# A change to a kernel

A Trainium2 kernel in Tile for eight cores. Each change is traced through the code before it is run; then its result is given, and at the end why.

## The inputs

From the reference program:

~~~python
kernel_name = 'mk_flamingo_gated_d1_seqx_r4_c52141'
~~~

The reference program's inputs, by name, type and shape, before any split over the cores:

~~~text
x: bfloat16 [8, 256, 512]
ctx_512: bfloat16 [8, 256, 128]
g_xattn: bfloat16 [1]
g_ffn: bfloat16 [1]
L0_ffn_gate_w: bfloat16 [1408, 512]
L0_ffn_up_w: bfloat16 [1408, 512]
L0_ffn_down_w: bfloat16 [512, 1408]
L0_ffn_gate_s: bfloat16 [1408]
L0_ffn_up_s: bfloat16 [1408]
L0_ffn_down_s: bfloat16 [512]
~~~

## The kernel

This version passes the check below.

~~~python
import concourse.bass as bass
from concourse import mybir
from concourse.libnrt import (
    PhysicalAddress,
    get_dma_mask_from_physical,
    logical_to_physical_core_id,
)
F32 = mybir.dt.float32
BF16 = mybir.dt.bfloat16
ALU = mybir.AluOpType
AF = mybir.ActivationFunctionType
ENG = mybir.EngineType
BRANCH = (ENG.PE, ENG.Activation, ENG.DVE, ENG.Pool, ENG.SP)
N_CORES = 8
GROUPS = [list(range(N_CORES))]
EPS = 1e-5
NT = 11
K_NORM2 = 170.0
def input_shard_spec():
    cores = ("core_a", "core_b", "hbm")
    return {
        "x": (cores, None, None),
        "ctx_512": (cores, None, None),
    }
def kernel(tc, ins, outs):
    nc = tc.nc
    x, ctx = ins["x"], ins["ctx_512"]
    gw, uw, dw = ins["L0_ffn_gate_w"], ins["L0_ffn_up_w"], ins["L0_ffn_down_w"]
    gs, us, ds = ins["L0_ffn_gate_s"], ins["L0_ffn_up_s"], ins["L0_ffn_down_s"]
    out = outs[0]
    with (
        tc.tile_pool(name="one", bufs=1) as one,
        tc.tile_pool(name="work", bufs=2) as work,
        tc.tile_pool(name="small", bufs=4) as small,
        tc.tile_pool(name="pp", bufs=3) as pp,
        tc.tile_pool(name="psc", bufs=2, space=bass.MemoryType.PSUM) as psc,
        tc.tile_pool(name="pgu", bufs=2, space=bass.MemoryType.PSUM) as pgu,
        tc.tile_pool(name="ppv", bufs=1, space=bass.MemoryType.PSUM) as ppv,
        tc.tile_pool(name="ptr", bufs=1, space=bass.MemoryType.PSUM) as ptr,
    ):
        x_sb = one.tile([128, 2, 512], BF16, name="x_sb")
        ctx_sb = one.tile([128, 2, 8, 16], BF16, name="ctx_sb")
        s_rows = one.tile([2 * NT, 128], BF16, name="s_rows")
        s_col = one.tile([128, 2 * NT], F32, name="s_col")
        h_col = one.tile([128, NT], F32, name="h_col")
        c_col = one.tile([128, NT], F32, name="c_col")
        ds_row = one.tile([128, 512], BF16, name="ds_row")
        ds_tg = one.tile([128, 512], BF16, name="ds_tg")
        g_t = one.tile([128, 4, NT * 128], BF16, name="g_t")
        u_t = one.tile([128, 4, NT * 128], BF16, name="u_t")
        d_t = one.tile([128, NT, 512], BF16, name="d_t")
        d_s = one.tile([128, NT, 512], BF16, name="d_s")
        g_in = one.tile([128, 2], BF16, name="g_in")
        tg_x = one.tile([128, 1], F32, name="tg_x")
        sq = one.tile([128, 16, 16], F32, name="sq")
        norm2 = one.tile([128, 16], F32, name="norm2")
        too_long = one.tile([128, 16], BF16, name="too_long")
        flag = one.tile([1, 1], mybir.dt.int32, name="flag")
        tg = one.tile([128, 2], F32, name="tg")
        ones = one.tile([128, 128], BF16, name="ones")
        ident = one.tile([128, 128], BF16, name="ident")
        neg_half = one.tile([128, 1], F32, name="neg_half")
        v_aug = one.tile([128, 2, 8, 17], BF16, name="v_aug")
        knat = one.tile([128, 2, 4 * 144], BF16, name="knat")
        km = one.tile([128, 4, 2, 128], BF16, name="km")
        recv = [
            one.tile([128, 8, n], BF16, name=f"recv{i}") for i, n in enumerate((512, 256, 256))
        ]
        class LayerNorm:
            def __init__(self, name, chunks):
                self.name, self.chunks = name, chunks
                self.st = small.tile([128, chunks, 6], F32, name=f"st_{name}", tag="st")
            def stats(self, i, src):
                nc.vector.bn_stats(self.st[:, i], src)
            def aggregate(self):
                self.mv = small.tile([128, 2], F32, name=f"mv_{self.name}", tag="mv")
                self.ve = small.tile([128, 1], F32, name=f"ve_{self.name}", tag="ve")
                nc.vector.bn_aggr(self.mv[:], self.st[:])
                nc.vector.tensor_scalar(self.ve[:], self.mv[:, 1:2], EPS, None, ALU.add)
            def rstd(self):
                self.rs = small.tile([128, 1], F32, name=f"rs_{self.name}", tag="rs")
                nc.gpsimd.tensor_tensor(self.rs[:], self.ve[:], neg_half[:], ALU.pow)
            def apply(self, dst, src):
                nc.vector.tensor_scalar(
                    dst, src, self.mv[:, 0:1], self.rs[:, 0:1], ALU.subtract, ALU.mult
                )
        kps, qt = {}, {}
        def keys_transposed(half):
            kps[half] = ptr.tile([128, 2, 2, 128], BF16, name=f"kps{half}", tag="tr")
            for j in range(2):
                for t in range(2):
                    lo = 128 * (2 * half + j)
                    nc.tensor.transpose(kps[half][:, j, t], knat[:, t, lo : lo + 128], ident[:])
        sc_of, p_of, pv_of, x1_of, ln_of = {}, {}, {}, {}, {}
        def unit(i):
            return i // 8, (i % 8) // 2, i % 2
        def scores(i):
            s, j, t = unit(i)
            sc_of[i] = psc.tile([128, 2, 4, 128], F32, name=f"sc{i}", tag="sc")
            for h in range(2):
                rows = slice(64 * h, 64 * (h + 1))
                nc.tensor.matmul(
                    sc_of[i][:, h], lhsT=km[rows, j, t], rhs=qt[s][rows], start=True, stop=True
                )
        def exponent(i):
            p_of[i] = pp.tile([128, 2, 4, 128], BF16, name=f"p{i}", tag="p")
            nc.scalar.activation(p_of[i][:], sc_of[i][:], AF.Exp, scale=0.25)
        def values(i):
            s, j, t = unit(i)
            hb = j // 2
            first = i % 4 == 0
            if first:
                pv_of[s, hb] = ppv.tile([128, 16, 17], F32, name=f"pv{s}{hb}", tag="pv")
            for h in range(2):
                for g in range(4):
                    nc.tensor.matmul(
                        pv_of[s, hb][:, 8 * (j % 2) + 4 * h + g], lhsT=p_of[i][:, h, g],
                        rhs=v_aug[:, t, 2 * j + h], start=first and h == 0 and g == 0,
                        stop=t == 1, skip_group_check=True,
                    )
            if i in (3, 7):
                finalize(s, hb)
        def finalize(s, hb):
            pv = pv_of[s, hb]
            if hb == 0:
                x1_of[s] = one.tile([128, 512], F32, name=f"x1_{s}")
                ln_of[s] = LayerNorm(f"f{s}", 2)
            rec = small.tile([128, 16, 1], F32, name=f"rec{s}{hb}", tag="rec")
            nc.vector.reciprocal(rec[:], pv[:, :, 16:17])
            at = work.tile([128, 16, 16], F32, name=f"at{s}{hb}", tag="at")
            nc.vector.tensor_tensor(
                at[:], pv[:, :, 0:16], rec[:].to_broadcast([128, 16, 16]), ALU.mult
            )
            cols = slice(256 * hb, 256 * (hb + 1))
            nc.vector.scalar_tensor_tensor(
                x1_of[s][:, cols], at[:].rearrange("p h d -> p (h d)"), tg_x[:],
                x_sb[:, s, cols], ALU.mult, ALU.add,
            )
            ln_of[s].stats(hb, x1_of[s][:, cols])
        def subtract_max():
            q_half = one.tile([128, 2, 2, 4, 128], BF16, name="q_half")
            nc.vector.memset(q_half[:], 0.0)
            for s in range(2):
                for h in range(2):
                    rows = slice(64 * h, 64 * (h + 1))
                    nc.vector.tensor_copy(q_half[rows, s, h], qt[s][rows])
            with tc.For_i(0, 4, name="pairs") as j:
                for s, h, g0 in [(s, h, g0) for s in range(2) for h in range(2) for g0 in (0, 2)]:
                    sn = pgu.tile([128, 2, 256], F32, name=f"sn{s}{h}{g0}", tag="gu")
                    for n in range(2):
                        nc.tensor.matmul(
                            sn[:, n], lhsT=q_half[:, s, h, g0 + n],
                            rhs=km[:, bass.ds(j, 1)].rearrange("p c t k -> p (c t k)"),
                            start=True, stop=True,
                        )
                    top = small.tile([128, 2], F32, name=f"top{s}{h}{g0}", tag="top")
                    nc.vector.tensor_reduce(
                        out=top[:], in_=sn[:], axis=mybir.AxisListType.X, op=ALU.max
                    )
                    bias = small.tile([128, 2], F32, name=f"bias{s}{h}{g0}", tag="bias")
                    nc.vector.tensor_scalar(bias[:], top[:], -0.25, None, ALU.mult)
                    pn = work.tile([128, 2, 256], BF16, name=f"pn{s}{h}{g0}", tag="pn")
                    for n in range(2):
                        nc.scalar.activation(
                            pn[:, n], sn[:, n], AF.Exp, bias=bias[:, n : n + 1], scale=0.25
                        )
                    pt_ps = pgu.tile([128, 2, 2, 128], BF16, name=f"pt_ps{s}{h}{g0}", tag="gu")
                    for n in range(2):
                        for t in range(2):
                            nc.tensor.transpose(
                                pt_ps[:, n, t], pn[:, n, 128 * t : 128 * (t + 1)], ident[:]
                            )
                    pt = work.tile([128, 2, 2, 128], BF16, name=f"pt{s}{h}{g0}", tag="pt")
                    nc.vector.tensor_copy(pt[:], pt_ps[:])
                    pv = ptr.tile([128, 2, 17], F32, name=f"pvx{s}{h}{g0}", tag="tr")
                    for n in range(2):
                        for t in range(2):
                            nc.tensor.matmul(
                                pv[:, n], lhsT=pt[:, n, t],
                                rhs=v_aug[:, t, bass.ds(2 * j + h, 1)].rearrange("p c e -> p (c e)"),
                                start=t == 0, stop=t == 1,
                            )
                    rec = small.tile([128, 2, 1], F32, name=f"recx{s}{h}{g0}", tag="recx")
                    nc.vector.reciprocal(rec[:], pv[:, :, 16:17])
                    at = work.tile([128, 2, 16], F32, name=f"atx{s}{h}{g0}", tag="atx")
                    nc.vector.tensor_tensor(
                        at[:], pv[:, :, 0:16], rec[:].to_broadcast([128, 2, 16]), ALU.mult
                    )
                    cols = x_sb[:, s, bass.ds(128 * j + (64 * h + 16 * g0), 32)]
                    nc.vector.scalar_tensor_tensor(
                        cols, at[:].rearrange("p h d -> p (h d)"), tg[:, 0:1], cols,
                        ALU.mult, ALU.add,
                    )
            for i in (12, 13):
                nc.scalar.activation(
                    sc_of[i][:].rearrange("p h g q -> p (h g q)"),
                    x_sb[:].rearrange("p s e -> p (s e)"), AF.Copy, scale=0.0,
                )
            nc.vector.memset(qt[1][:], 0.0)
            nc.vector.memset(tg_x[:], 0.0)
            nc.vector.memset(pv_of[1, 0][:], 1.0)
            for hb in range(2):
                cols = slice(256 * hb, 256 * (hb + 1))
                nc.vector.tensor_copy(x1_of[0][:, cols], x_sb[:, 0, cols])
                ln_of[0].stats(hb, x1_of[0][:, cols])
        zq = {}
        def queries_apply(s):
            zq[s] = work.tile([128, 4, 2, 4, 16], BF16, name=f"zq{s}", tag="zq")
            src = x_sb[:, s].rearrange("p (j h g d) -> p j h g d", j=4, h=2, g=4)
            dst = zq[s][:].rearrange("p g h j d -> p j h g d")
            for h in range(2):
                lns[s].apply(dst[:, :, h], src[:, :, h])
        def queries_transpose(s):
            qt[s] = one.tile([128, 4, 128], BF16, name=f"qt{s}")
            n = 2 if s == 0 else 4
            for g0 in range(0, 4, n):
                ps = pgu.tile([128, n, 128], BF16, name=f"qps{s}{g0}", tag="gu")
                for g in range(n):
                    nc.tensor.transpose(
                        ps[:, g], zq[s][:, g0 + g].rearrange("p h j d -> p (h j d)"), ident[:]
                    )
                if g0:
                    nc.scalar.copy(qt[s][:, g0 : g0 + n], ps[:])
                else:
                    nc.vector.tensor_copy(qt[s][:, g0 : g0 + n], ps[:])
        with tc.manual_schedule():
            nc.sync.dma_start(out=x_sb[:, 0], in_=x[0, 0:128, :])
            nc.scalar.dma_start(
                out=ctx_sb[:], in_=ctx[0].rearrange("(t p) (k d) -> p t k d", p=128, d=16)
            )
            nc.vector.memset(ones[:], 1.0)
            nc.vector.memset(neg_half[:], -0.5)
            nc.sync.dma_start(out=x_sb[:, 1], in_=x[0, 128:256, :])
            warm = small.tile([128, 1], F32, name="warm", tag="warm")
            nc.scalar.activation(warm[:], neg_half[:], AF.Exp)
            for i in range(3):
                lo, hi = 512 * i, min(512 * (i + 1), NT * 128)
                k0, k1 = 4 * i, min(4 * (i + 1), NT)
                nc.sync.dma_start_transpose(
                    out=d_t[:, k0:k1], in_=dw[:, 128 * k0 : 128 * k1]
                )
                for src, dst in ((gw, g_t), (uw, u_t)):
                    nc.sync.dma_start_transpose(out=dst[:, :, lo:hi], in_=src[lo:hi, :])
            nc.gpsimd.affine_select(
                out=ident[:], in_=ones[:], pattern=[[-1, 128]], compare_op=ALU.is_equal,
                fill=0.0, base=0, channel_multiplier=1,
            )
            for i, name in enumerate(("g_xattn", "g_ffn")):
                nc.gpsimd.dma_start(
                    out=g_in[:, i : i + 1],
                    in_=ins[name][:].unsqueeze(0).to_broadcast([128, 1]),
                )
            nc.gpsimd.dma_start(out=ds_row[:], in_=ds[:].unsqueeze(0).to_broadcast([128, 512]))
            for w, src in enumerate((gs, us)):
                nc.gpsimd.dma_start(
                    out=s_rows[NT * w : NT * (w + 1), :],
                    in_=src.rearrange("(k p) -> k p", p=128),
                )
            nc.vector.memset(knat[:], 0.0)
            nc.vector.memset(v_aug[:, :, :, 16:17], 1.0)
            heat = psc.tile([128, 4, 128], F32, name="heat", tag="sc")
            for i in range(6):
                nc.tensor.matmul(
                    heat[:], lhsT=ones[:], rhs=ones[:].unsqueeze(1).to_broadcast([128, 4, 128]),
                    start=True, stop=True,
                )
            lns = [LayerNorm(f"q{s}", 1) for s in range(2)]
            lns[0].stats(0, x_sb[:, 0])
            for h in range(2):
                nc.vector.tensor_copy(
                    knat[:].rearrange("p t (j e) -> p t j e", e=144)[:, :, :, 64 * h : 64 * h + 16],
                    ctx_sb[:].rearrange("p t (j h) d -> p t j h d", h=2)[:, :, :, h],
                )
            lns[0].aggregate()
            lns[0].rstd()
            nc.gpsimd.tensor_copy(v_aug[:, :, :, 0:16], ctx_sb[:])
            keys_transposed(0)
            nc.scalar.copy(km[:, 0:2], kps[0][:])
            queries_apply(0)
            queries_transpose(0)
            scores(0)
            exponent(0)
            scores(1)
            nc.scalar.activation(tg[:], g_in[:], AF.Tanh)
            nc.gpsimd.tensor_copy(tg_x[:], tg[:, 0:1])
            nc.gpsimd.tensor_tensor(
                sq[:], ctx_sb[:].rearrange("p t k d -> p (t k) d"),
                ctx_sb[:].rearrange("p t k d -> p (t k) d"), ALU.mult,
            )
            keys_transposed(1)
            lns[1].stats(0, x_sb[:, 1])
            lns[1].aggregate()
            lns[1].rstd()
            nc.vector.tensor_copy(km[:, 2:4], kps[1][:])
            queries_apply(1)
            nc.gpsimd.tensor_scalar(ds_tg[:], ds_row[:], tg[:, 1:2], None, ALU.mult)
            def scale_down(k0, k1):
                for k in range(k0, k1):
                    nc.gpsimd.tensor_tensor(d_s[:, k], d_t[:, k], ds_tg[:], ALU.mult)
            scale_down(0, 6)
            for i in range(8):
                if i:
                    exponent(i)
                if i == 7:
                    scores(9)
                    values(7)
                    continue
                scores(i + 2)
                values(i)
                if i == 2:
                    queries_transpose(1)
                if i == 4:
                    nc.vector.tensor_reduce(
                        out=norm2[:], in_=sq[:], axis=mybir.AxisListType.X, op=ALU.add
                    )
                    nc.vector.tensor_scalar(too_long[:], norm2[:], K_NORM2, None, ALU.is_gt)
                if i == 6:
                    fl_ps = ptr.tile([1, 16], F32, name="fl_ps", tag="tr")
                    nc.tensor.matmul(
                        fl_ps[:], lhsT=ones[:, 0:1], rhs=too_long[:], start=True, stop=True
                    )
                    nc.vector.tensor_reduce(
                        out=flag[:], in_=fl_ps[:], axis=mybir.AxisListType.X, op=ALU.max
                    )
                if i == 3:
                    s_ps = pgu.tile([128, 2 * NT], BF16, name="s_ps", tag="gu")
                    nc.tensor.transpose(s_ps[:], s_rows[:], ident[0 : 2 * NT, 0 : 2 * NT])
                    nc.vector.tensor_copy(s_col[:], s_ps[:])
                    nc.vector.tensor_scalar(h_col[:], s_col[:, 0:NT], 0.5, None, ALU.mult)
                    nc.vector.tensor_tensor(c_col[:], h_col[:], s_col[:, NT:], ALU.mult)
            def gate_up(w, k, b):
                return (g_t, u_t)[w][:, b, 128 * k : 128 * (k + 1)]
            groups = [(s, k, min(k + 2, NT)) for s in range(2) for k in range(0, NT, 2)]
            gu_of, zt_of, zps_of = {}, {}, {}
            hdn = [one.tile([128, NT, 128], BF16, name=f"hdn{s}") for s in range(2)]
            pieces = []
            def normalize(s):
                ln_of[s].apply_to = work.tile([128, 512], BF16, name=f"zf{s}", tag="z")
                ln_of[s].apply(ln_of[s].apply_to[:], x1_of[s][:])
            def transpose_z(s):
                pool, tag = ((ptr, "tr"), (ppv, "pv"))[s]
                ps = pool.tile([128, 4, 128], BF16, name=f"zps{s}", tag=tag)
                if s not in zt_of:
                    zt_of[s] = one.tile([128, 4, 128], BF16, name=f"zt{s}")
                for b in range(4):
                    nc.tensor.transpose(
                        ps[:, b], ln_of[s].apply_to[:, 128 * b : 128 * (b + 1)], ident[:]
                    )
                nc.vector.tensor_copy(zt_of[s][:], ps[:])
            def multiply(n, only=None, redo=False):
                s, k0, k1 = groups[n]
                pool, tag = ((pgu, "gu"), (psc, "sc"))[n in (4, 5, 8, 9)]
                if only in (None, 0) and not redo:
                    gu_of[n] = pool.tile([128, 2, 2, 128], F32, name=f"gu{n}", tag=tag)
                for k in range(k0, k1) if only is None else (k0 + only,):
                    for w in range(2):
                        for b in range(4):
                            nc.tensor.matmul(
                                gu_of[n][:, w, k - k0], lhsT=gate_up(w, k, b),
                                rhs=zt_of[s][:, b], start=b == 0, stop=b == 3,
                            )
            def gate(n):
                s, k0, k1 = groups[n]
                th = small.tile([128, 2, 128], F32, name=f"th{n}", tag="th")
                for k in range(k0, k1):
                    nc.scalar.activation(
                        th[:, k - k0], gu_of[n][:, 0, k - k0], AF.Tanh, scale=h_col[:, k : k + 1]
                    )
                w = k1 - k0
                nc.vector.scalar_tensor_tensor(
                    th[:, 0:w], th[:, 0:w], 1.0, gu_of[n][:, 0, 0:w], ALU.add, ALU.mult
                )
                for k in range(k0, k1):
                    nc.vector.scalar_tensor_tensor(
                        hdn[s][:, k], th[:, k - k0], c_col[:, k : k + 1],
                        gu_of[n][:, 1, k - k0], ALU.mult, ALU.mult,
                    )
            def project(s, lo, hi):
                pool, tag = (ppv, "pv") if s == 1 and lo == 0 else (ptr, "tr")
                yo = pool.tile([128, hi - lo], F32, name=f"yo{s}{lo}", tag=tag)
                for k in range(NT):
                    nc.tensor.matmul(
                        yo[:], lhsT=hdn[s][:, k], rhs=d_s[:, k, lo:hi],
                        start=k == 0, stop=k == NT - 1,
                    )
                o = one.tile([128, hi - lo], BF16, name=f"o{s}{lo}")
                nc.vector.tensor_tensor(o[:], yo[:], x1_of[s][:, lo:hi], ALU.add)
                pieces.append((s, lo, hi, o))
            ln_of[0].aggregate()
            ln_of[0].rstd()
            scale_down(6, 10)
            normalize(0)
            for i in range(8, 16):
                exponent(i)
                if i >= 13:
                    gate(i - 13)
                if i >= 12:
                    multiply(i - 12)
                if i + 2 < 16:
                    scores(i + 2)
                if i == 9:
                    unsafe = nc.values_load(flag[:], engines=BRANCH, min_val=0, max_val=128)
                if i == 11:
                    transpose_z(0)
                values(i)
                if i == 11:
                    with tc.If(unsafe > 0, name="long_keys"):
                        subtract_max()
                        ln_of[0].aggregate()
                        ln_of[0].rstd()
                        normalize(0)
                        transpose_z(0)
                    finalize(1, 0)
            finalize(1, 1)
            gate(3)
            multiply(4)
            ln_of[1].aggregate()
            ln_of[1].rstd()
            scale_down(10, NT)
            normalize(1)
            multiply(5)
            gate(4)
            transpose_z(1)
            gate(5)
            multiply(6)
            project(0, 0, 512)
            for n in range(6, 12):
                if n + 1 < 12:
                    multiply(n + 1)
                gate(n)
            project(1, 0, 256)
            project(1, 256, 512)
            with tc.collective(
                replica_groups=GROUPS, shared_outs=[r[:] for r in recv], sems=6
            ) as cc:
                for arm in tc.SwitchCoreId([ENG.Pool, ENG.SP, ENG.Activation], n=256):
                    r = arm.logical % N_CORES
                    base = arm.logical - r
                    par = arm.node_id_4
                    me = arm.pa.phys
                    def phys(q):
                        return logical_to_physical_core_id(base + q, par, trn_type="TRN2")
                    ph0 = phys(0)
                    pa0 = PhysicalAddress.from_phys(ph0, node_id=par)
                    groups = ((1, 4), (4, 8))
                    if r == 0:
                        cc.wait_entry_barrier(synchronizes=[t[:] for t in recv])
                    for i, (s, lo, hi, o) in enumerate(pieces):
                        if r:
                            cc.remote_dma(
                                recv[i][:, r], o[:], remote_sem=cc.sems[2 * i + (r >= 4)],
                                pid=pa0.pnc, routing_id=pa0.rid,
                                dma_engine_mask=get_dma_mask_from_physical(me, ph0),
                            )
                            continue
                        dst = out[:, 128 * s : 128 * (s + 1), lo:hi].rearrange("r p e -> p r e")
                        nc.sync.dma_start(out=dst[:, 0], in_=o[:])
                        for j, (r0, r1) in enumerate(groups):
                            total = sum(
                                get_dma_mask_from_physical(phys(q), ph0).bit_count()
                                for q in range(r0, r1)
                            )
                            cc.wait_inc(cc.sems[2 * i + j], total, acquire=[recv[i][:, r0:r1]])
                            queue = nc.scalar if i and j else nc.sync
                            queue.dma_start(out=dst[:, r0:r1], in_=recv[i][:, r0:r1])
~~~

## The check

Each version is built for the chip and then run in the instruction-level simulator with its race detector on. The run must end, and the outputs must be finite and agree with the reference within bounds. A version can fail by a data race, a semaphore race, a deadlock, NaN or inf, wrong values, a read of memory that it has not written, or a refusal by the build. The simulator fills memory that was never written with NaN and refuses most reads of bytes that still belong to an earlier tile. Tile gives a tile its slot at its first write; tiles of one tag take their slots in the order in which the code first writes them, while other ready work may be reordered; a deadlock over slots is found when the kernel is built.

## Change 1, to the kernel above

~~~diff
--- before.py
+++ after.py
@@ -35,8 +35,7 @@
         tc.tile_pool(name="pp", bufs=3) as pp,
         tc.tile_pool(name="psc", bufs=2, space=bass.MemoryType.PSUM) as psc,
         tc.tile_pool(name="pgu", bufs=2, space=bass.MemoryType.PSUM) as pgu,
-        tc.tile_pool(name="ppv", bufs=1, space=bass.MemoryType.PSUM) as ppv,
-        tc.tile_pool(name="ptr", bufs=1, space=bass.MemoryType.PSUM) as ptr,
+        tc.tile_pool(name="pm", bufs=2, space=bass.MemoryType.PSUM) as pm,
     ):
         x_sb = one.tile([128, 2, 512], BF16, name="x_sb")
         ctx_sb = one.tile([128, 2, 8, 16], BF16, name="ctx_sb")
@@ -85,8 +84,19 @@
                     dst, src, self.mv[:, 0:1], self.rs[:, 0:1], ALU.subtract, ALU.mult
                 )
         kps, qt = {}, {}
+        def bank(shape, dtype, name):
+            whole = pm.tile([128, 512 if dtype == F32 else 1024], dtype, name=name, tag="m")
+            n = 1
+            for d in shape[1:]:
+                n *= d
+            flat = whole[0 : shape[0], 0:n]
+            if len(shape) == 2:
+                return flat
+            dims = "abc"[: len(shape) - 1]
+            sizes = {d: e for d, e in zip(dims[1:], shape[2:])}
+            return flat.rearrange(f"p ({' '.join(dims)}) -> p {' '.join(dims)}", **sizes)
         def keys_transposed(half):
-            kps[half] = ptr.tile([128, 2, 2, 128], BF16, name=f"kps{half}", tag="tr")
+            kps[half] = bank([128, 2, 2, 128], BF16, f"kps{half}")
             for j in range(2):
                 for t in range(2):
                     lo = 128 * (2 * half + j)
@@ -107,36 +117,36 @@
             nc.scalar.activation(p_of[i][:], sc_of[i][:], AF.Exp, scale=0.25)
         def values(i):
             s, j, t = unit(i)
-            hb = j // 2
-            first = i % 4 == 0
-            if first:
-                pv_of[s, hb] = ppv.tile([128, 16, 17], F32, name=f"pv{s}{hb}", tag="pv")
+            if t == 0:
+                pv_of[s, j] = bank([128, 8, 17], F32, f"pv{s}{j}")
             for h in range(2):
                 for g in range(4):
                     nc.tensor.matmul(
-                        pv_of[s, hb][:, 8 * (j % 2) + 4 * h + g], lhsT=p_of[i][:, h, g],
-                        rhs=v_aug[:, t, 2 * j + h], start=first and h == 0 and g == 0,
+                        pv_of[s, j][:, 4 * h + g], lhsT=p_of[i][:, h, g],
+                        rhs=v_aug[:, t, j + 4 * h], start=t == 0 and h == 0 and g == 0,
                         stop=t == 1, skip_group_check=True,
                     )
-            if i in (3, 7):
-                finalize(s, hb)
-        def finalize(s, hb):
-            pv = pv_of[s, hb]
-            if hb == 0:
+        def pair(t, j):
+            return t.rearrange("p (h j e) -> p h j e", h=2, j=4)[:, :, j]
+        def finalize(s, j):
+            pv = pv_of[s, j]
+            if j == 0:
                 x1_of[s] = one.tile([128, 512], F32, name=f"x1_{s}")
-                ln_of[s] = LayerNorm(f"f{s}", 2)
-            rec = small.tile([128, 16, 1], F32, name=f"rec{s}{hb}", tag="rec")
+                ln_of[s] = LayerNorm(f"f{s}", 8)
+            rec = small.tile([128, 8, 1], F32, name=f"rec{s}{j}", tag="rec")
             nc.vector.reciprocal(rec[:], pv[:, :, 16:17])
-            at = work.tile([128, 16, 16], F32, name=f"at{s}{hb}", tag="at")
+            at = work.tile([128, 8, 16], F32, name=f"at{s}{j}", tag="at")
             nc.vector.tensor_tensor(
-                at[:], pv[:, :, 0:16], rec[:].to_broadcast([128, 16, 16]), ALU.mult
+                at[:], pv[:, :, 0:16], rec[:].to_broadcast([128, 8, 16]), ALU.mult
             )
-            cols = slice(256 * hb, 256 * (hb + 1))
             nc.vector.scalar_tensor_tensor(
-                x1_of[s][:, cols], at[:].rearrange("p h d -> p (h d)"), tg_x[:],
-                x_sb[:, s, cols], ALU.mult, ALU.add,
+                pair(x1_of[s][:], j), at[:].rearrange("p (h g) d -> p h (g d)", h=2), tg_x[:],
+                pair(x_sb[:, s], j), ALU.mult, ALU.add,
             )
-            ln_of[s].stats(hb, x1_of[s][:, cols])
+            pair_stats(s, j)
+        def pair_stats(s, j):
+            for h in range(2):
+                ln_of[s].stats(2 * j + h, pair(x1_of[s][:], j)[:, h])
         def subtract_max():
             q_half = one.tile([128, 2, 2, 4, 128], BF16, name="q_half")
             nc.vector.memset(q_half[:], 0.0)
@@ -172,12 +182,12 @@
                             )
                     pt = work.tile([128, 2, 2, 128], BF16, name=f"pt{s}{h}{g0}", tag="pt")
                     nc.vector.tensor_copy(pt[:], pt_ps[:])
-                    pv = ptr.tile([128, 2, 17], F32, name=f"pvx{s}{h}{g0}", tag="tr")
+                    pv = bank([128, 2, 17], F32, f"pvx{s}{h}{g0}")
                     for n in range(2):
                         for t in range(2):
                             nc.tensor.matmul(
                                 pv[:, n], lhsT=pt[:, n, t],
-                                rhs=v_aug[:, t, bass.ds(2 * j + h, 1)].rearrange("p c e -> p (c e)"),
+                                rhs=v_aug[:, t, bass.ds(j + 4 * h, 1)].rearrange("p c e -> p (c e)"),
                                 start=t == 0, stop=t == 1,
                             )
                     rec = small.tile([128, 2, 1], F32, name=f"recx{s}{h}{g0}", tag="recx")
@@ -186,30 +196,30 @@
                     nc.vector.tensor_tensor(
                         at[:], pv[:, :, 0:16], rec[:].to_broadcast([128, 2, 16]), ALU.mult
                     )
-                    cols = x_sb[:, s, bass.ds(128 * j + (64 * h + 16 * g0), 32)]
+                    cols = x_sb[:, s, bass.ds(64 * j + (256 * h + 16 * g0), 32)]
                     nc.vector.scalar_tensor_tensor(
                         cols, at[:].rearrange("p h d -> p (h d)"), tg[:, 0:1], cols,
                         ALU.mult, ALU.add,
                     )
-            for i in (12, 13):
+            for i in (11, 12):
                 nc.scalar.activation(
                     sc_of[i][:].rearrange("p h g q -> p (h g q)"),
                     x_sb[:].rearrange("p s e -> p (s e)"), AF.Copy, scale=0.0,
                 )
             nc.vector.memset(qt[1][:], 0.0)
             nc.vector.memset(tg_x[:], 0.0)
-            nc.vector.memset(pv_of[1, 0][:], 1.0)
-            for hb in range(2):
-                cols = slice(256 * hb, 256 * (hb + 1))
-                nc.vector.tensor_copy(x1_of[0][:, cols], x_sb[:, 0, cols])
-                ln_of[0].stats(hb, x1_of[0][:, cols])
+            nc.vector.memset(pv_of[1, 1], 1.0)
+            for s, pairs in ((0, range(4)), (1, range(1))):
+                for j in pairs:
+                    nc.vector.tensor_copy(pair(x1_of[s][:], j), pair(x_sb[:, s], j))
+                    pair_stats(s, j)
         zq = {}
         def queries_apply(s):
-            zq[s] = work.tile([128, 4, 2, 4, 16], BF16, name=f"zq{s}", tag="zq")
-            src = x_sb[:, s].rearrange("p (j h g d) -> p j h g d", j=4, h=2, g=4)
-            dst = zq[s][:].rearrange("p g h j d -> p j h g d")
-            for h in range(2):
-                lns[s].apply(dst[:, :, h], src[:, :, h])
+            zq[s] = work.tile([128, 4, 8, 16], BF16, name=f"zq{s}", tag="zq")
+            src = x_sb[:, s].rearrange("p (c g d) -> p c g d", c=8, g=4)
+            dst = zq[s][:].rearrange("p g c d -> p c g d")
+            for g in (slice(0, 2), slice(2, 4)) if s == 0 else (slice(0, 4),):
+                lns[s].apply(dst[:, :, g], src[:, :, g])
         def queries_transpose(s):
             qt[s] = one.tile([128, 4, 128], BF16, name=f"qt{s}")
             n = 2 if s == 0 else 4
@@ -217,12 +227,9 @@
                 ps = pgu.tile([128, n, 128], BF16, name=f"qps{s}{g0}", tag="gu")
                 for g in range(n):
                     nc.tensor.transpose(
-                        ps[:, g], zq[s][:, g0 + g].rearrange("p h j d -> p (h j d)"), ident[:]
-                    )
-                if g0:
-                    nc.scalar.copy(qt[s][:, g0 : g0 + n], ps[:])
-                else:
-                    nc.vector.tensor_copy(qt[s][:, g0 : g0 + n], ps[:])
+                        ps[:, g], zq[s][:, g0 + g].rearrange("p c d -> p (c d)"), ident[:]
+                    )
+                nc.vector.tensor_copy(qt[s][:, g0 : g0 + n], ps[:])
         with tc.manual_schedule():
             nc.sync.dma_start(out=x_sb[:, 0], in_=x[0, 0:128, :])
             nc.scalar.dma_start(
@@ -269,13 +276,14 @@
             for h in range(2):
                 nc.vector.tensor_copy(
                     knat[:].rearrange("p t (j e) -> p t j e", e=144)[:, :, :, 64 * h : 64 * h + 16],
-                    ctx_sb[:].rearrange("p t (j h) d -> p t j h d", h=2)[:, :, :, h],
+                    ctx_sb[:, :, 4 * h : 4 * h + 4],
                 )
             lns[0].aggregate()
             lns[0].rstd()
             nc.gpsimd.tensor_copy(v_aug[:, :, :, 0:16], ctx_sb[:])
-            keys_transposed(0)
-            nc.scalar.copy(km[:, 0:2], kps[0][:])
+            for half in range(2):
+                keys_transposed(half)
+                nc.scalar.copy(km[:, 2 * half : 2 * half + 2], kps[half])
             queries_apply(0)
             queries_transpose(0)
             scores(0)
@@ -287,69 +295,69 @@
                 sq[:], ctx_sb[:].rearrange("p t k d -> p (t k) d"),
                 ctx_sb[:].rearrange("p t k d -> p (t k) d"), ALU.mult,
             )
-            keys_transposed(1)
             lns[1].stats(0, x_sb[:, 1])
             lns[1].aggregate()
             lns[1].rstd()
-            nc.vector.tensor_copy(km[:, 2:4], kps[1][:])
             queries_apply(1)
             nc.gpsimd.tensor_scalar(ds_tg[:], ds_row[:], tg[:, 1:2], None, ALU.mult)
             def scale_down(k0, k1):
                 for k in range(k0, k1):
                     nc.gpsimd.tensor_tensor(d_s[:, k], d_t[:, k], ds_tg[:], ALU.mult)
-            scale_down(0, 6)
+            scale_down(0, 5)
             for i in range(8):
                 if i:
                     exponent(i)
-                if i == 7:
-                    scores(9)
-                    values(7)
-                    continue
                 scores(i + 2)
                 values(i)
+                if i % 2:
+                    finalize(*unit(i)[:2])
                 if i == 2:
                     queries_transpose(1)
-                if i == 4:
-                    nc.vector.tensor_reduce(
-                        out=norm2[:], in_=sq[:], axis=mybir.AxisListType.X, op=ALU.add
-                    )
-                    nc.vector.tensor_scalar(too_long[:], norm2[:], K_NORM2, None, ALU.is_gt)
-                if i == 6:
-                    fl_ps = ptr.tile([1, 16], F32, name="fl_ps", tag="tr")
-                    nc.tensor.matmul(
-                        fl_ps[:], lhsT=ones[:, 0:1], rhs=too_long[:], start=True, stop=True
-                    )
-                    nc.vector.tensor_reduce(
-                        out=flag[:], in_=fl_ps[:], axis=mybir.AxisListType.X, op=ALU.max
-                    )
                 if i == 3:
                     s_ps = pgu.tile([128, 2 * NT], BF16, name="s_ps", tag="gu")
                     nc.tensor.transpose(s_ps[:], s_rows[:], ident[0 : 2 * NT, 0 : 2 * NT])
                     nc.vector.tensor_copy(s_col[:], s_ps[:])
                     nc.vector.tensor_scalar(h_col[:], s_col[:, 0:NT], 0.5, None, ALU.mult)
                     nc.vector.tensor_tensor(c_col[:], h_col[:], s_col[:, NT:], ALU.mult)
+                if i == 4:
+                    nc.vector.tensor_reduce(
+                        out=norm2[:], in_=sq[:], axis=mybir.AxisListType.X, op=ALU.add
+                    )
+                    nc.vector.tensor_scalar(too_long[:], norm2[:], K_NORM2, None, ALU.is_gt)
+                if i == 6:
+                    fl_ps = pgu.tile([1, 16], F32, name="fl_ps", tag="gu")
+                    nc.tensor.matmul(
+                        fl_ps[:], lhsT=ones[:, 0:1], rhs=too_long[:], start=True, stop=True
+                    )
+                    nc.vector.tensor_reduce(
+                        out=flag[:], in_=fl_ps[:], axis=mybir.AxisListType.X, op=ALU.max
+                    )
             def gate_up(w, k, b):
                 return (g_t, u_t)[w][:, b, 128 * k : 128 * (k + 1)]
             groups = [(s, k, min(k + 2, NT)) for s in range(2) for k in range(0, NT, 2)]
-            gu_of, zt_of, zps_of = {}, {}, {}
+            gu_of, zt_of, zf_of = {}, {}, {}
             hdn = [one.tile([128, NT, 128], BF16, name=f"hdn{s}") for s in range(2)]
             pieces = []
+            halves = [slice(256 * n, 256 * (n + 1)) for n in range(2)]
             def normalize(s):
-                ln_of[s].apply_to = work.tile([128, 512], BF16, name=f"zf{s}", tag="z")
-                ln_of[s].apply(ln_of[s].apply_to[:], x1_of[s][:])
+                zf_of[s] = work.tile([128, 512], BF16, name=f"zf{s}", tag="z")
+                for cols in halves:
+                    ln_of[s].apply(zf_of[s][:, cols], x1_of[s][:, cols])
             def transpose_z(s):
-                pool, tag = ((ptr, "tr"), (ppv, "pv"))[s]
-                ps = pool.tile([128, 4, 128], BF16, name=f"zps{s}", tag=tag)
                 if s not in zt_of:
                     zt_of[s] = one.tile([128, 4, 128], BF16, name=f"zt{s}")
-                for b in range(4):
-                    nc.tensor.transpose(
-                        ps[:, b], ln_of[s].apply_to[:, 128 * b : 128 * (b + 1)], ident[:]
-                    )
-                nc.vector.tensor_copy(zt_of[s][:], ps[:])
+                for n in range(2):
+                    if s == 0:
+                        ps = pgu.tile([128, 2, 128], BF16, name=f"zps{s}{n}", tag="gu")
+                    else:
+                        ps = bank([128, 2, 128], BF16, f"zps{s}{n}")
+                    for b in range(2):
+                        lo = 128 * (2 * n + b)
+                        nc.tensor.transpose(ps[:, b], zf_of[s][:, lo : lo + 128], ident[:])
+                    nc.vector.tensor_copy(zt_of[s][:, 2 * n : 2 * n + 2], ps[:])
             def multiply(n, only=None, redo=False):
                 s, k0, k1 = groups[n]
-                pool, tag = ((pgu, "gu"), (psc, "sc"))[n in (4, 5, 8, 9)]
+                pool, tag = ((pgu, "gu"), (psc, "sc"))[n in (5, 6, 9, 10)]
                 if only in (None, 0) and not redo:
                     gu_of[n] = pool.tile([128, 2, 2, 128], F32, name=f"gu{n}", tag=tag)
                 for k in range(k0, k1) if only is None else (k0 + only,):
@@ -376,49 +384,46 @@
                         gu_of[n][:, 1, k - k0], ALU.mult, ALU.mult,
                     )
             def project(s, lo, hi):
-                pool, tag = (ppv, "pv") if s == 1 and lo == 0 else (ptr, "tr")
-                yo = pool.tile([128, hi - lo], F32, name=f"yo{s}{lo}", tag=tag)
+                yo = bank([128, hi - lo], F32, f"yo{s}{lo}")
                 for k in range(NT):
                     nc.tensor.matmul(
-                        yo[:], lhsT=hdn[s][:, k], rhs=d_s[:, k, lo:hi],
+                        yo, lhsT=hdn[s][:, k], rhs=d_s[:, k, lo:hi],
                         start=k == 0, stop=k == NT - 1,
                     )
                 o = one.tile([128, hi - lo], BF16, name=f"o{s}{lo}")
-                nc.vector.tensor_tensor(o[:], yo[:], x1_of[s][:, lo:hi], ALU.add)
+                nc.vector.tensor_tensor(o[:], yo, x1_of[s][:, lo:hi], ALU.add)
                 pieces.append((s, lo, hi, o))
             ln_of[0].aggregate()
             ln_of[0].rstd()
-            scale_down(6, 10)
+            scale_down(5, 10)
             normalize(0)
             for i in range(8, 16):
                 exponent(i)
                 if i >= 13:
                     gate(i - 13)
-                if i >= 12:
-                    multiply(i - 12)
+                if i >= 11:
+                    multiply(i - 11)
                 if i + 2 < 16:
                     scores(i + 2)
                 if i == 9:
                     unsafe = nc.values_load(flag[:], engines=BRANCH, min_val=0, max_val=128)
-                if i == 11:
+                values(i)
+                if i == 10:
                     transpose_z(0)
-                values(i)
-                if i == 11:
                     with tc.If(unsafe > 0, name="long_keys"):
                         subtract_max()
                         ln_of[0].aggregate()
                         ln_of[0].rstd()
                         normalize(0)
                         transpose_z(0)
-                    finalize(1, 0)
-            finalize(1, 1)
-            gate(3)
-            multiply(4)
+                if i % 2:
+                    finalize(*unit(i)[:2])
             ln_of[1].aggregate()
             ln_of[1].rstd()
             scale_down(10, NT)
+            gate(3)
+            multiply(5)
             normalize(1)
-            multiply(5)
             gate(4)
             transpose_z(1)
             gate(5)
~~~

### Trace

1. Hunks in order.
 - Pools: `ppv` and `ptr` (one bank each) become `pm`, tag "m", bufs=2.
 - `bank()`: a full-bank tile, returned as an AP view.
 - `keys_transposed` uses `bank`.
 - `values`/`finalize` work per pair (s, j), 8 heads of 17, with KV head `j + 4*h` and 8 stats chunks.
 - `subtract_max`: `pvx` in tag "m", new dynamic indices, sc (11, 12), memset of `pv_of[1, 1]`, copies for s=1 pair 0.
 - `queries_apply`/`queries_transpose`: layout (g, c, d).
 - `knat` fill takes `4h:4h+4`; both `km` halves are copied on ScalarE.
 - Main loop: `scale_down(0, 5)`, finalize on odd i, `fl_ps` in "gu".
 - `normalize` and `transpose_z` run in halves; sc-tag groups become 5, 6, 9, 10.
 - `project` uses `bank`. Second loop: If at i=10, `multiply` from i=11, `gate(3)` and `multiply(5)` before `normalize(1)`.

2. PSUM space. `psc` is 2 x 4 KiB = 4 banks. `pgu` is 2 x 2 KiB = 2 banks, and `pm` is 2 x 2 KiB = 2 banks. The total is 8, and the Trainium skill's PSUM page gives 8 banks per partition. It fits exactly.

3. `bank` shapes. [128,2,2,128] BF16: n=512, dims "abc", sizes b=2, c=128. [128,8,17] F32: n=136, b=17. [128,512]: returned flat, one bank. Callers drop `[:]` (`yo`, `kps[half]`, `pv_of[1, 1]`) or index the AP; each is an AP operand. All are legal.

4. Does the new head order agree everywhere? `knat` puts head 4h+j at column 144j+64h. The slice for pair j starts at 128j, so the head lands on row 64h+16j. For j=3: 432-384=48 and 496-384=112. Block 2 ends at 288+64+16=368, below 384, so no stray head enters. `zq` puts head c at column 16c; with c=4h+j that is 64h+16j, the same row. `scores` contracts rows 64h..64h+63, where `km` is nonzero only at that head. V is `v_aug[:, t, j + 4 * h]`. Output columns are 64(j+4h)+16g = 256h+64j+16g, and `pair` with (h j e), e=64, selects just those. `at` as "p h (g d)" is [128,2,64], equal to the pair view. Weights still see natural column order. Consistent.

5. Stats: `2 * j + h` runs 0..7, 64 columns each, so all 512 are covered by 8 equal chunks before `aggregate`. For s=0 the last is `finalize(0, 3)` at i=7; for s=1 it is i=15. Every `st` entry has a writer.

6. Accumulation in `pv`. `start` is true only for t=0, h=0, g=0. By the skill's PSUM page this clears the bank's bits, so the other seven t=0 groups overwrite and the t=1 ones add. Each pv owns a bank, so no other tile's start can clear it midway.

7. Slots of "m": kps0, kps1, pv00, pv01 and so on. Trip i=2 needs kps1's or pv00's slot; the former was freed by the `km` copy, and `finalize(0, 0)` frees the latter. At i=8, pv10 waits on finalize(0,2), issued at i=5. No wait points forward.

8. Slots of "sc": at i=10, `scores(12)` takes sc10's slot after `exponent(10)`. Live then are sc11 and sc12, matching `for i in (11, 12)`. scores(15) is issued at i=13 after exponent(13). multiply(5) comes after exponent(15) and multiply(6) after `gate(5)`. gu9 and gu10 come after gate(8) and gate(9) are reached in turn: multiply(9) needs gu5 or gu6, gated already, and multiply(10) the other. Closed.

9. Slots of "gu": gu0 at i=11, gu1 at 12. At i=13 gate(0) precedes multiply(2); at 14 gate(1) precedes multiply(3); at 15 gate(2) precedes multiply(4). gu7 and gu8 follow gate(3) and gate(4). gu11 follows gate(9) and needs only gu7 gone. `qps`, `s_ps`, `fl_ps` and the zps0 tiles are each read by a VectorE instruction right after. No cycle.

10. Is the branch consistent after the move? At i=10, `finalize(1, 0)` has run (i=9), so x1_of[1] pair 0 holds unguarded values. The loop `(1, range(1))` rewrites it from corrected `x_sb` and redoes stats 0 and 1. Pair 1 is half accumulated: `nc.vector.memset(pv_of[1, 1], 1.0)` replaces the t=0 sum. Then values(11) adds exp(0)=1 terms over set bits, so column 16 is positive and finite. Pairs 2 and 3 use zeroed scores: sc12 by the write, sc13 to sc15 through zero `qt[1]`. With `tg_x`=0 the result is x_sb. `zt_of[0]` is rebuilt before its first reader, multiply(0) at i=11. The branch is right.

11. Inside the loop over pairs, `pvx` shares "m" with live pv11. Could the second pvx wait for pv11, which is released only after the If? There are two slots: pv11 holds one, and the other was freed by finalize(1,0). Slots come from a free pool at first write, so pvx tiles can cycle through the one free slot, each freed by its `at` read. A strict rotation would lock here, but allocation from the free pool does not.

12. Dynamic indices: `j + 4 * h` reaches 7 of 8. The `cols` start reaches 192+256+32=480, and with 32 it ends at 512. In bounds.

13. Who writes `km[:, 2:4]` before scores(4)? The ScalarE copy in the prologue, after keys_transposed(1). `values_load` at i=9 follows the flag write at i=6, and the If at i=10 follows the load.

14. `scale_down` covers 0-5, 5-10, 10-11, all before `project`. `transpose_z(1)` needs two "m" slots with pv12 and pv13 finalized; normalize(1) precedes it. multiply(5) reads zt_of[0] only. yo tiles follow in order.

15. Operands: `queries_apply` has three free dims (8, 2 or 4, 16). GpSimd gets no PSUM operand. Each matmul output stays in one bank.

16. No fault found. The riskiest access is `pvx` beside the live pv11 in a two-slot tag. It is closed by finalize(1, 0) at i=9 freeing the other slot and by each pvx being read before the next. Forecast: it should pass.

Verdict before the run: it passes the check (chance of passing: 84 in 100).

### Result

The version deadlocked.

~~~text
concourse.bass_interp.DeadlockException: Deadlock detected!
Tile pvx000_516 (needed by I-487, BassTileLoopBlock from kernel.py::157) is waiting for a slot of tag 'm' of pool 'pm' (bufs=2); only 1 of that tag's slots is held (by pv11_462), but this control-flow block can't start until as many are free as its body uses.
If the tiles on a line above must be live at the same time, raise bufs= for their tag or give some of them another tag.
Core 0, ins I-715, InstActivation from kernel.py::205 deadlocked waiting for instruction I-687, InstTensorScalarPtr from kernel.py::200 to complete in instruction I-715
Core 0, ins I-715, InstActivation from kernel.py::205 deadlocked waiting for instruction I-525, InstTensorScalarPtr from kernel.py::200 to complete in instruction I-715
Core 0, ins I-715, InstActivation from kernel.py::205 deadlocked waiting for instruction I-487, BassTileLoopBlock from kernel.py::157 to start in instruction I-715
Core 0, ins I-716, InstActivation from kernels/tile_own_e
~~~

## Trying a fix

The message says that `BassTileLoopBlock` I-487 needs `pvx000_516` in tag 'm' of `pm` (bufs=2), that pv11 holds one slot, and that the block cannot start until as many slots are free as its body uses. The loop body first-writes eight `pvx` tiles through `bank`, so it uses both slots. `values(10)` allocates `pv_of[1, 1]`, and `finalize(1, 1)` releases it only at i=11, after the `If` at i=10. One free slot therefore never becomes two; step 11 assumed that it sufficed. The line `pv = bank([128, 2, 17], F32, f"pvx{s}{h}{g0}")` set this off. The listing is cut after its third Core 0 line. A repair must take `pvx` from a tag with no tile live across the loop. Both "gu" slots are free there, and no ninth PSUM bank exists for another tag.

~~~diff
--- before.py
+++ after.py
@@ -183,5 +183,5 @@
                     pt = work.tile([128, 2, 2, 128], BF16, name=f"pt{s}{h}{g0}", tag="pt")
                     nc.vector.tensor_copy(pt[:], pt_ps[:])
-                    pv = bank([128, 2, 17], F32, f"pvx{s}{h}{g0}")
+                    pv = pgu.tile([128, 2, 17], F32, name=f"pvx{s}{h}{g0}", tag="gu")
                     for n in range(2):
                         for t in range(2):
~~~

The loop then uses no "m" slot, so pv11 may stay live. All "gu" tiles written before the `If` have been read by then, and `gu0` comes at i=11. Three tiles per pass share two slots: `sn` is free after its exponentials, before `pvx`, and `pt_ps` after its copy, before the next `sn`. PSUM stays at 8 banks. The remaining risk is a fault in the new head order or the branch values that the deadlock hid. Chance of passing: 88 in 100.

The patched version passed the check.

The run confirms that the check passes once `pvx` leaves tag "m"; the patched version was not run on a chip. The patch cures the fault for the check: the loop no longer asks for `pv11`'s slot. It gives up the part of the change that put `pvx` in "m", and `pvx` now shares two "gu" slots with `sn` and `pt_ps`. The try's "A repair must take `pvx` from a tag with no tile live across the loop" is too strong: the message asks only for enough free slots when the block starts, so an order in which no tile of tag "m" is live across the loop would also meet it.

## Why change 1 failed

The deciding rule comes from the message: where no tile that the body uses holds a slot of a tag yet, as with "m" in this loop, a control-flow block, here a Tile loop, starts only when that tag has as many free slots as the body uses, so a slot that could be reused inside the body does not count twice.

In the first kernel `pvx` used pool `ptr`, tag "tr", with one slot. The tile live across the branch was `pv10`, in pool `ppv`. Separate tags protected the loop.

On a chip. The build stops while the instructions are being ordered, so no program exists and nothing reaches a chip.

The trace in hindsight. Step 11 found the right pair, `pvx` beside the live `pv11`, then closed it with "allocation from the free pool does not". It assumed that the eight tiles could pass one at a time through a single slot, as straight-line code might allow, without asking what a `For_i` block must have before it starts. Step 16 repeats the error.

Step 8 misorders the tail: `multiply(9)` is issued before `gate(8)`, and `multiply(10)` before `gate(9)`. This is harmless, because `gu5` and `gu6` were gated earlier. The "gu" slots, also used by the loop, were correctly free: both `zps0` tiles are copied out before the If. The patched version relies on this, since it puts `pvx` there.

To carry over. When pool tags are merged, or a branch is moved, around a Tile loop or another control-flow block, count the slots each tag needs in the body and compare that number with the tag's slots less those held by its tiles that are live across the block and that the body does not use. Where no tile that the body uses holds one of these slots yet, the whole number needed must be free before the block starts; one slot cycling is not enough when the body uses two.
